# A change to a kernel

A Trainium2 kernel in raw Bass. Each change is traced through the code before it is run; then its result is given, and at the end why.

## The inputs

From the reference program:

~~~python
kernel_name = 'mk_prb_d1_jaxref_r4_11a083'
~~~

The reference program's inputs, by name, type and shape:

~~~text
L0_attn_x: float32 [16, 1024, 256]
L0_attn_Wk: float32 [256, 256]
L0_attn_bk: float32 [256]
L0_attn_Wv: float32 [256, 256]
L0_attn_bv: float32 [256]
L0_attn_Wq: float32 [256, 256]
L0_attn_bq: float32 [256]
L0_attn_Wkp: float32 [256, 256]
L0_attn_bkp: float32 [256]
L0_attn_Wqp: float32 [256, 256]
L0_attn_bqp: float32 [256]
L0_attn_phase_scale: float32 [256]
L0_attn_ln_g: float32 [256]
L0_attn_ln_b: float32 [256]
L0_attn_Wo: float32 [256, 256]
L0_attn_bo: float32 [256]
L0_ffn_Wr: float32 [8, 256]
L0_ffn_Wqkv: float32 [8, 256, 384]
L0_ffn_Wo: float32 [8, 128, 256]
~~~

## The kernel

This version passes the check below. Parts that the changes do not touch are left out, as marked.

~~~python
from contextlib import ExitStack
import numpy as np
import concourse.bass as bass
import concourse.mybir as mybir
F32 = mybir.dt.float32
F32R = mybir.dt.float32r
BF16 = mybir.dt.bfloat16
I32 = mybir.dt.int32
I16 = mybir.dt.int16
U32 = mybir.dt.uint32
ALU = mybir.AluOpType
ACT = mybir.ActivationFunctionType
AX = mybir.AxisListType
P = 128
NB, SEQ, D = 16, 1024, 256
NTOK = NB * SEQ
CH = 64
FC = D // P
HALF = 512
TPH = HALF // P
TPB = SEQ // P
UNITS = NB * (SEQ // HALF) * FC
PAIRS = UNITS - 4
HALVES = UNITS // 2
E, HP, ROT = 8, 128, 64
RH = ROT // 2
K = SEQ // 8
GROW = D + 3 * RH
QW = 3 * HP + 2
EPS = 1e-5
TWO_PI = float(2 * np.pi)
ROUND = float(1.5 * 2 ** 23)
MASKED = -1e30
SCALE = float(HP) ** -0.5
EXPERT_UNITS = NB * E
def build(nc, x, Wk, bk, Wv, bv, Wq, bq, Wkp, bkp, Wqp, bqp, phase_scale, ln_g, ln_b, Wo, bo, Wr, Wqkv, Wfo,
          rope, out):
    with ExitStack() as ctx:
        def sb(name, shape, dt=F32):
            return ctx.enter_context(nc.sbuf_tensor(name, shape, dt))
        def sem(name):
            return ctx.enter_context(nc.semaphore(name))
        xn_rows = nc.dram_tensor("xn_rows", [NTOK, GROW], F32, kind="Internal").ap()
        logit_rows = nc.dram_tensor("logit_rows", [2, NB, E, SEQ], F32, kind="Internal").ap()
        ident = sb("ident", [P, P])
        ident_bf = sb("ident_bf", [P, P], BF16)
        causal = sb("causal", [P, K], BF16)
# ... lines 48 to 113 left out
        tanh_flat = tanhs[:, :, :, :].rearrange("p s n t -> p (s n t)")
        xg = trig_flat[:, 0:8 * GROW].rearrange("p (s w) -> p s w", s=8)
        xp = trig_flat[:, 8 * GROW:8 * GROW + 4 * D].rearrange("p (s w) -> p s w", s=4)
        xg_split = w_split[:, 0, :, :, :].rearrange("p c h d -> p (c h d)").rearrange(
            "p (s h w) -> p s h w", s=2, h=2)
        qkv = retr_sq[:, :, :, :].rearrange("p s c t -> p (s c t)")[:, 0:4 * QW].rearrange("p (s w) -> p s w", s=4)
# ... lines 120 to 133 left out
        ps = [ctx.enter_context(nc.psum_tensor(f"bank{i}", [P, 512], F32)) for i in range(8)]
# ... lines 135 to 155 left out
        lg_in, exp_done, gate_step, top_step, ids_mm, ids_done, row_base_set, wr_col_done = [sem(n) for n in (
            "lg_in", "exp_done", "gate_step", "top_step", "ids_mm", "ids_done", "row_base_set",
            "wr_col_done")]
        gathered = [sem(f"gathered{i}") for i in range(8)]
        scattered = [sem(f"scattered{i}") for i in range(4)]
        (ids_in_set, ids_out_set, xg_mm, xg_hi_done, xg_lo_done, wx_hi_done, wx_lo_done, qkv_mm, turn_done, rope_done, qkv_done,
         gate_done, qkt_mm, qkt_done, score_mm, max_done, prob_done, probt_mm, probt_done, av_mm,
         av_done, xp_mm, denom_done, scale_done, xp_done) = [sem(n) for n in (
            "ids_in_set", "ids_out_set", "xg_mm", "xg_hi_done", "xg_lo_done", "wx_hi_done", "wx_lo_done", "qkv_mm", "turn_done", "rope_done",
            "qkv_done", "gate_done", "qkt_mm", "qkt_done", "score_mm", "max_done", "prob_done",
            "probt_mm", "probt_done", "av_mm", "av_done", "xp_mm", "denom_done", "scale_done", "xp_done")]
        block = ctx.enter_context(nc.Block())
        def wait(eng, s, count):
            if not isinstance(count, int) or count > 0:
                eng.wait_ge(s, count)
        def settle(eng, passed):
            eng.sem_inc(passed, 1)
        def run_steps(eng, step, begin=-4):
            for s in range(begin, 8):
                step(s // 8, s % 8, s)
            with eng.Fori(1, UNITS // 8 - 1) as k:
                for m in range(8):
                    step(k, m, None)
            for s in range(UNITS - 8, UNITS + 7):
                step(s // 8, s % 8, s)
        def has(s, lo, hi):
            return s is None or lo <= s < hi
        def run_expert_steps(eng, step):
            for i in range(-5, 8):
                step(i // 8, i % 8, i)
            with eng.Fori(1, EXPERT_UNITS // 8 - 2) as k:
                for m in range(8):
                    step(k, m, None)
            for i in range(EXPERT_UNITS - 16, EXPERT_UNITS + 3):
                step(i // 8, i % 8, i)
# ... lines 191 to 195 left out
        def _(sp):
            def load_x(b, slot, i):
                sp.dma_start(x_sb[:, slot, 2 * i:2 * i + 2], x_tiles[b][:, 2 * i:2 * i + 2]
                             ).then_inc(x_in[slot][i], 16)
            for n, w in enumerate((Wk, Wq, Wkp, Wqp, Wv, Wo)):
                sp.dma_start(w_nat[:, n], w.rearrange("(a p) d -> p a d", p=P)).then_inc(w_in, 16)
            for n, v in enumerate((bk, bq, bkp, bqp, bv, phase_scale, ln_g, ln_b)):
                sp.dma_start(vec_rows[2 * n:2 * n + 2, :], v.rearrange("(a p) -> a p", p=P)).then_inc(vec_in, 16)
            sp.dma_start(bo_row[:, :], bo.rearrange("(a n) -> a n", a=1)).then_inc(bo_in, 16)
            sp.dma_start(wr_nat[:, :], Wr).then_inc(wr_in, 16)
            for i in range(TPB // 2):
                load_x(0, 0, i)
            for slot in range(2):
                sp.dma_start(xn_sb[:, slot, :, D:GROW], rope.rearrange("(t p) d -> p t d", p=P)
                             ).then_inc(rope_in, 16)
            for i in range(TPB // 2):
                load_x(1, 1, i)
            def step(k, m, s):
                b = 2 * k + m // 4
                slot = (m // 4) % 2
                if s == UNITS:
                    for half in range(2):
                        sp.wait_ge(lg_out[half], 32 * NB)
                    sp.wait_ge(trig_done, 2 * UNITS)
                    for part, place in enumerate((lg, gate)):
                        sp.dma_start(place, logit_rows[part].rearrange("b e t -> (b e) t")).then_inc(lg_in, 16)
                if m % 4 == 1 and has(s, 0, UNITS):
                    sp.wait_ge(xn_done, 8 * b + 8)
                    if s is not None and s < 4:
                        sp.wait_ge(rope_in, 32)
                    sp.dma_start(xn_tiles[b], xn_sb[:, slot]).then_inc(xn_out[slot], 16)
                if m % 2 == 1 and has(s, 1, UNITS):
                    half = m // 2 % 2
                    sp.wait_ge(lg_copied, 4 * k + m // 2 + 1)
                    for part in range(2):
                        sp.dma_start(logit_rows[part, b][:, half * HALF:(half + 1) * HALF],
                                     lg_sb[part * E:(part + 1) * E, half, :]).then_inc(lg_out[half], 16)
                if has(s, 2, UNITS - 6):
                    xb = 2 * k + (m - 2) // 4
                    sp.wait_ge(base1_done, 8 * k + m - 1)
                    load_x(xb + 2, ((m - 2) // 4) % 2, (m - 2) % 4)
                if m % 2 == 0 and has(s, 8, UNITS + 7):
                    h_b, j = 2 * k + (m - 8) // 4, ((m - 8) // 2) % 2
                    sp.wait_ge(final_done, 4 * (4 * k + (m - 8) // 2) + 4)
                    sp.dma_start(out_tiles[h_b][:, TPH * j:TPH * j + TPH, :],
                                 base_sb[:, ((m - 8) // 4) % 2, TPH * j:TPH * j + TPH, :]).then_inc(out_out[j], 16)
            run_steps(sp, step)
            sp.wait_ge(base_done, UNITS)
            sp.dma_start(w_fo, Wfo.rearrange("e j d -> j e d")).then_inc(wfo_in, 16)
            for j in range(2):
                sp.wait_ge(xn_out[j], 16 * NB // 2)
            for e in range(E):
                sp.dma_start(w_qkv[:, e, :, 0:3 * HP], Wqkv[e].rearrange("(h p) j -> p h j", p=P)
                             ).then_inc(ffn_in, 16)
            for j in range(2):
                sp.wait_ge(out_out[j], 16 * NB)
        @block.tensor
        def _(pe):
            pe.wait_ge(pool_set, 4)
            pe.wait_ge(w_in, 16 * 6)
            for n in range(4):
                for a in range(2):
                    for c in range(2):
                        mm = pe.transpose(ps[n][:, c * D + a * P:c * D + (a + 1) * P],
                                          w_nat[:, 2 + n, a, c * P:(c + 1) * P], ident[:, :])
                mm.then_inc(wt_mm, 1)
            pe.wait_ge(vec_in, 16 * 8)
            pe.transpose(ps[4][:, 0:16], vec_rows[:, :], ident[0:16, 0:16]).then_inc(vec_mm, 1)
            pe.wait_ge(wr_in, 16)
            for c in range(2):
                mm = pe.transpose(ps[5][:, c * E:(c + 1) * E], wr_nat[:, c * P:(c + 1) * P], ident[0:E, 0:E])
            mm.then_inc(vec_mm, 1)
            pe.wait_ge(wt_done, 4)
            pe.wait_ge(vec_done, 2)
            for n in range(2):
                for c in range(2):
                    for a in range(2):
                        mm = pe.matmul(ps[n][:, c * D:(c + 1) * D], w_nat[:, n, a, c * P:(c + 1) * P],
                                       w_tr[:, n, a, :], start=(a == 0), stop=(a == 1))
                mm.then_inc(fold_mm, 1)
            for n in range(2):
                for c in range(2):
                    for a in range(2):
                        mm = pe.matmul(ps[2][:, 2 * n + c:2 * n + c + 1], w_tr[:, n, a, c * P:(c + 1) * P],
                                       vec[:, n, a:a + 1], start=(a == 0), stop=(a == 1))
            mm.then_inc(fold_mm, 1)
            pe.wait_ge(dve_set, 6)
            for c in range(2):
                mm = pe.matmul(ps[3][:, 0:D], mean_w[:, :], wo_g[:, c, :], start=(c == 0), stop=(c == 1))
            mm.then_inc(fold_mm, 1)
            pe.wait_ge(bo_in, 16)
            for c in range(2):
# ... lines 288 to 291 left out
            K_BANK, Q_BANK, TP_BANK, LG_BANK = ps[0], ps[1], ps[4], ps[5]
            def step(k, m, s):
                u = 8 * k + m
                b = 2 * k + m // 4
                j, f = (m // 2) % 2, m % 2
                slot = (m // 4) % 2
                if has(s, 0, UNITS):
                    wait(pe, lo_done, u - m % 2 + 2)
                    for n, bank, ready in ((0, K_BANK, k_mm), (1, Q_BANK, q_mm), (2, ps[2 + m % 2], v_mm)):
                        if n < 2:
                            wait(pe, tanh_done, 2 * u - 1 + n)
                        else:
                            wait(pe, bound_done, u - 1)
                        for g, (wp, part) in enumerate(((0, xn_lo), (1, xn_hi), (0, xn_hi))):
                            for c in range(2):
                                mm = pe.matmul(bank[:, :], w_split[:, n, c, wp, f * P:(f + 1) * P],
                                               part[:, j, c, :], start=(g + c == 0), stop=(g + c == 3))
                        mm.then_inc(ready, 1)
                    if m % 2 == 0:
                        wait(pe, lg_copied, 4 * k + m // 2)
                    for c in range(2):
                        mm = pe.matmul(LG_BANK[0:2 * E, :], wr_split[:, c, :, :].rearrange("p h e -> p (h e)"),
                                       (xn_lo, xn_hi)[m % 2][:, j, c, :], start=(m % 2 + c == 0),
                                       stop=(m % 2 + c == 2))
                    if m % 2 == 1:
                        mm.then_inc(lg_mm, 1)
                if has(s, -3, PAIRS + 1):
                    q, mq = u - 1, (m - 1) % 8
                    wait(pe, xn_done, 2 * q + 10)
                    wait(pe, hi_done, q + 4)
                    for t in range(2):
                        for c in range(2):
                            mm = pe.transpose(TP_BANK[:, c * D + t * P:c * D + (t + 1) * P],
                                              xn_sb[:, (mq // 4 + 1) % 2, 2 * (mq % 4) + t, c * P:(c + 1) * P],
                                              ident[:, :])
                    mm.then_inc(tp_mm, 1)
                first = m % 2 == 0
                if has(s, 4, UNITS + 4):
                    h, mh = 4 * k + (m - (4 if first else 5)) // 2, ((m - (4 if first else 5)) // 2) % 2
                    wait(pe, square_done, 2 * h + 2)
                    for t in range(0, 2) if first else range(2, 4):
                        bank = ps[6 + t % 2]
                        wait(pe, proj_done, 4 * h + t - 1)
                        for c in range(2):
                            pe.matmul(bank[:, 0:D + 1], retr[:, mh, c, t * P:(t + 1) * P], wo_c[:, c, :],
                                      start=(c == 0), stop=(c == 1))
                        for c in range(2):
                            mm = pe.matmul(bank[:, D + 1:D + 2], retr_sq[:, mh, c, t * P:(t + 1) * P],
                                           ones[:, 0:1], start=(c == 0), stop=(c == 1))
                        mm.then_inc(proj_mm, 1)
            run_steps(pe, step)
            pe.wait_ge(top_step, 64)
            pe.wait_ge(proj_done, 4 * HALVES)
            pe.transpose(ps[0][:, 0:P], picked[:, :], ident[:, :]).then_inc(ids_mm, 1)
            pe.wait_ge(ids_done, 1)
            pe.wait_ge(wfo_in, 16)
            def expert_step(k, m, i):
                n = 8 * k + m
                if has(i, 0, EXPERT_UNITS):
                    if m == 0:
                        wait(pe, wx_lo_done, k + 2 if i is None else min(k + 2, 2 * E))
                    wait(pe, xg_lo_done, n + 1)
                    row = k // 2 % 2 * 2
                    for g, (xpart, wp) in enumerate(((1, 0), (0, 1), (0, 0))):
                        for c in range(2):
                            mm = pe.matmul(ps[1][:, 0:QW], xg_split[:, m % 2, xpart, c * P:(c + 1) * P],
                                           w_cur[:, row + c, wp, :], start=(g + c == 0), stop=(g + c == 3))
                    mm.then_inc(qkv_mm, 1)
                if has(i, 1, EXPERT_UNITS + 1):
                    wait(pe, rope_done, n)
                    for t in range(2):
                        mm = pe.transpose(ps[2][:, t * K:(t + 1) * K], qkv[:, (m - 1) % 4, t * HP:(t + 1) * HP],
                                          ident[:, :])
                    mm.then_inc(qkt_mm, 1)
                if has(i, 2, EXPERT_UNITS + 2):
                    wait(pe, prob_done, n - 1)
                    pe.transpose(ps[4][:, 0:K], probs[:, m % 2, :], ident[:, :]).then_inc(probt_mm, 1)
                if has(i, 3, EXPERT_UNITS + 3):
                    wait(pe, av_done, n - 2)
                    if i is not None and i > EXPERT_UNITS:
                        wait(pe, xp_done, n - 4)
                    pe.matmul(ps[6 + (m - 3) % 2][:, 0:D], av_t[:, (m - 3) % 2, :],
                              w_fo[:, (k + (m - 3) // 8) // 2, :], start=True, stop=True).then_inc(xp_mm, 1)
                if has(i, 1, EXPERT_UNITS + 1):
                    u = (m - 1) % 2
                    wait(pe, qkt_done, n)
                    pe.matmul(ps[3][:, 0:K], qk_t[:, u, 0, :], qk_t[:, u, 1, :], start=True, stop=False)
                    pe.matmul(ps[3][:, 0:K], ident_bf[:, :], causal[:, :], start=False, stop=True
                              ).then_inc(score_mm, 1)
                if has(i, 2, EXPERT_UNITS + 2):
                    wait(pe, probt_done, n - 1)
                    pe.matmul(ps[5][:, 0:K], qkv[:, (m - 2) % 4, 2 * HP:3 * HP], probs_t[:, m % 2, :],
                              start=True, stop=True).then_inc(av_mm, 1)
                if has(i, -2, EXPERT_UNITS - 2):
                    g = (m + 2) % 8
                    wait(pe, xg_lo_done, n + 2)
                    pe.wait_ge(gathered[g], 16 * (k + (m + 2) // 8) + 16)
                    for c in range(2):
                        mm = pe.transpose(ps[0][:, c * P:(c + 1) * P], xg[:, g, c * P:(c + 1) * P], ident[:, :])
                    mm.then_inc(xg_mm, 1)
            run_expert_steps(pe, expert_step)
        @block.scalar
        def _(act):
            nc.scalar.preload_act_table_set("silu_and_others")
            for n in range(4):
                act.wait_ge(wt_mm, n + 1)
                nc.scalar.activation(w_tr[:, n], ps[n][:, :].rearrange("p (c d) -> p c d", c=2), ACT.Copy
                                     ).then_inc(wt_done, 1)
            act.wait_ge(vec_mm, 1)
            nc.scalar.activation(vec[:, :, :], ps[4][:, 0:16].rearrange("p (n a) -> p n a", a=2), ACT.Copy
                                 ).then_inc(vec_done, 1)
            act.wait_ge(vec_mm, 2)
            nc.scalar.activation(wr_t[:, :, :], ps[5][:, 0:2 * E].rearrange("p (c e) -> p c e", c=2), ACT.Copy
                                 ).then_inc(vec_done, 1)
            for n in range(2):
                act.wait_ge(fold_mm, n + 1)
                nc.scalar.activation(w_split[:, n, :, 0, :], ps[n][:, :].rearrange("p (c d) -> p c d", c=2),
                                     ACT.Copy).then_inc(w_hi_done, 1)
            def step(k, m, s):
                u = 8 * k + m
                b = 2 * k + m // 4
                f, slot = m % 2, (m // 4) % 2
                q, mq = u - 1, (m - 1) % 8
                if s == UNITS + 2:
                    nc.scalar.preload_act_table_set("exp_and_others")
                    act.wait_ge(gate_step, 1)
                    nc.scalar.activation(gate, lg, ACT.Exp, scale=-1.0).then_inc(exp_done, 1)
                if has(s, -3, PAIRS + 1):
                    qslot = (mq // 4 + 1) % 2
                    if mq % 4 == 0:
                        wait(act, xn_out[qslot], 16 * (k + ((m - 1) // 4 + 1) // 2))
                    wait(act, base1_done, u - 4)
                    wait(act, shift_done, q + 5)
                    for t in range(2):
                        nc.scalar.activation(xn_sb[:, qslot, 2 * (mq % 4) + t, 0:D],
                                             x_sb[:, qslot, 2 * (mq % 4) + t, :], ACT.Identity,
                                             bias=shift[:, mq % 2, t:t + 1], scale=rstd[:, mq % 2, t:t + 1]
                                             ).then_inc(xn_done, 1)
                if has(s, 0, UNITS):
                    wait(act, frac_done, u - 1)
                    for n, (bank, ready) in enumerate(((ps[0], k_mm), (ps[1], q_mm))):
                        act.wait_ge(ready, u + 1)
                        nc.scalar.activation(tanhs[:, m % 2, n, :], bank[:, :], ACT.Tanh,
                                             bias=kq_bias[:, n, f:f + 1]).then_inc(tanh_done, 1)
                if has(s, 1, UNITS + 1):
                    p = (m - 1) % 2
                    wait(act, frac_done, u)
                    wait(act, turned_done, u - 2)
                    nc.scalar.activation(frac_abs[:, p], frac[:, p], ACT.Abs).then_inc(abs_done, 1)
                    nc.scalar.activation(trig[:, p, 1], frac[:, p], ACT.Sin, scale=TWO_PI).then_inc(trig_done, 1)
                    wait(act, abs_done, u)
                    nc.scalar.activation(trig[:, p, 0], frac_abs[:, p], ACT.Sin, scale=-TWO_PI,
                                         bias=halfpi[:, 0:1]).then_inc(trig_done, 1)
                if has(s, 2, UNITS + 2):
                    wait(act, retr_done, u - 1)
                    wait(act, proj_mm, 4 * (4 * k + (m - 2) // 2) - 4)
                    r = ((m - 2) // 2) % 2
                    nc.scalar.activation(retr_sq[:, r, f, :], retr[:, r, f, :], ACT.Square
                                         ).then_inc(square_done, 1)
                first = m % 2 == 0
                if has(s, 4, UNITS + 4):
                    h, mh = 4 * k + (m - (4 if first else 5)) // 2, ((m - (4 if first else 5)) // 2) % 2
                    wait(act, final_done, 4 * h - (6 if first else 4))
                    for t in range(0, 2) if first else range(2, 4):
                        wait(act, proj_mm, 4 * h + t + 1)
                        nc.scalar.activation(proj[:, mh, t, :], ps[6 + t % 2][:, 0:D + 2], ACT.Copy
                                             ).then_inc(proj_done, 1)
                if m % 2 == 1 and has(s, 1, UNITS):
                    wait(act, lg_mm, 4 * k + m // 2 + 1)
                    wait(act, lg_out[m // 2 % 2], 32 * b)
                    nc.scalar.activation(lg_sb[:, m // 2 % 2, :], ps[5][0:2 * E, :], ACT.Copy
                                         ).then_inc(lg_copied, 1)
                if has(s, -3, PAIRS + 1):
                    wait(act, tp_mm, q + 5)
                    wait(act, lo_done, q + 3)
                    both = ps[4][:, :].rearrange("p (c d) -> p c d", c=2)
                    nc.scalar.activation(xn_stage[:, mq % 2], both, ACT.Copy).then_inc(stage_done, 1)
                    nc.scalar.activation(xn_hi[:, mq // 2 % 2, :, mq % 2 * D:(mq % 2 + 1) * D], both, ACT.Copy
                                         ).then_inc(hi_done, 1)
            run_steps(act, step)
            def expert_step(k, m, i):
                n = 8 * k + m
                if has(i, 0, EXPERT_UNITS):
                    wait(act, qkv_mm, n + 1)
                    nc.scalar.activation(qkv[:, m % 4, :], ps[1][:, 0:QW], ACT.Copy).then_inc(qkv_done, 1)
                if has(i, 2, EXPERT_UNITS + 2):
                    wait(act, probt_mm, n - 1)
                    nc.scalar.activation(probs_t[:, m % 2, :], ps[4][:, 0:K], ACT.Copy).then_inc(probt_done, 1)
                if has(i, 1, EXPERT_UNITS + 1):
                    mp = (m - 1) % 4
                    wait(act, max_done, n)
                    nc.scalar.activation(probs[:, mp % 2, :], ps[3][:, 0:K], ACT.Exp, scale=SCALE,
                                         bias=neg_max[:, mp % 2:mp % 2 + 1], accum_out=row_sum[:, mp:mp + 1]
                                         ).then_inc(prob_done, 1)
                    wait(act, qkv_done, n)
                    nc.scalar.activation(gate_e[:, mp:mp + 1], qkv[:, mp, 3 * HP:3 * HP + 1], ACT.Exp, scale=-1.0
                                         ).then_inc(gate_done, 1)
                if has(i, 2, EXPERT_UNITS + 2):
                    wait(act, av_mm, n - 1)
                    nc.scalar.activation(av_t[:, m % 2, :], ps[5][:, 0:K], ACT.Copy).then_inc(av_done, 1)
                if has(i, -2, EXPERT_UNITS - 2):
                    wait(act, xg_mm, n + 3)
                    nc.scalar.activation(xg_split[:, m % 2, 0, :], ps[0][:, 0:D], ACT.Copy).then_inc(xg_hi_done, 1)
                if m == 1 and has(i, 0, EXPERT_UNITS - 16):
                    split_hi(k + 2)
            def split_hi(r):
                nc.scalar.activation(w_cur[:, r % 4, 0, :], w_rows[:, r, :], ACT.Copy
                                     ).then_inc(wx_hi_done, 1)
            act.wait_ge(ffn_in, 16 * E)
            act.wait_ge(wr_col_done, 2)
            act.wait_ge(v_mm, UNITS)
            act.wait_ge(lg_mm, 2 * NB)
            split_hi(0)
            split_hi(1)
            act.wait_ge(ids_done, 1)
            run_expert_steps(act, expert_step)
        @block.vector
        def _(dve):
            nc.vector.memset(ones[:, :], 1.0).then_inc(dve_set, 1)
            nc.vector.memset(mean_w[:, :], 1.0 / D).then_inc(dve_set, 1)
            nc.vector.memset(halfpi[:, :], float(np.pi / 2))
            nc.vector.memset(power[:, :], -0.5)
            nc.vector.memset(restart[:, :], 1.0).then_inc(bn_done, 1)
            nc.vector.memset(wo_c[:, :, D:D + 1], 1.0)
            dve.wait_ge(bn_done, 1)
            nc.vector.memset(restart[:, :].rearrange("p (n c) -> p n c", c=CH)[:, :, 0:1], 0.0
                             ).then_inc(bn_done, 1)
            BN0 = 2
            def step(k, m, s):
                u = 8 * k + m
                f = m % 2
                has_pair, has_unit, had_unit = has(s, -4, PAIRS), has(s, 0, UNITS), has(s, 1, UNITS + 1)
                has_stats = m % 2 == 0 and has(s, 6, UNITS + 5)
                first = m % 2 == 1
                has_final = has(s, 7, UNITS + 7)
                slot = (m // 4 + 1) % 2
                p = (m - 1) % 2
                if s == UNITS + 2:
                    dve.wait_ge(lg_in, 32)
                    nc.vector.tensor_tensor(lg, lg, gate, ALU.add).then_inc(gate_step, 1)
                if s == UNITS + 3:
                    dve.wait_ge(base_done, UNITS)
                    dve.wait_ge(exp_done, 1)
                    nc.vector.tensor_scalar(gate, gate, 1.0, None, ALU.add).then_inc(gate_step, 1)
                    dve.wait_ge(gate_step, 2)
                    nc.vector.reciprocal(gate2, gate).then_inc(gate_step, 1)
                both = tanhs[:, m % 2].rearrange("p n t -> p (n t)")
                def final(t):
                    mf = m - (7 if first else 8)
                    mh = (mf // 2) % 2
                    row = base_sb[:, (mf // 4) % 2, TPH * mh + t, :]
                    nc.vector.scalar_tensor_tensor(out=row, in0=proj[:, mh, t, 0:D],
                                                   scalar=rstd2[:, mh, t:t + 1], in1=row,
                                                   op0=ALU.mult, op1=ALU.add).then_inc(final_done, 1)
                if has_pair:
                    wait(dve, x_in[slot][m % 4], 16 * (k + (m // 4 + 1) // 2) + 16)
                    for t in range(2):
                        nc.vector.bn_stats(bn[:, m % 2, t, :], x_sb[:, slot, 2 * (m % 4) + t, :]).then_inc(bn_done, 1)
                if has_unit:
                    if s == 1:
                        wait(dve, frac_done, 1)
# ... lines 553 to 561 left out
                if has_unit:
                    wait(dve, trig_done, 2 * u - 2)
                    dve.wait_ge(whole_done, u + 1)
                    nc.vector.scalar_tensor_tensor(
                        out=frac[:, m % 2].rearrange("p n t -> p (n t)"), in0=both, scalar=turns[:, f:f + 1],
                        in1=whole[:, :].bitcast(I16).rearrange("p (t w) -> p t w", w=2)[:, :, 0],
                        op0=ALU.mult, op1=ALU.subtract).then_inc(frac_done, 1)
                if has_final:
                    if first:
# ... lines 571 to 586 left out
                if has_stats:
                    wait(dve, msq_done, h + 1)
                    nc.vector.scalar_tensor_tensor(out=var2[:, :], in0=total_sq, scalar=1.0 / D, in1=m_sq[:, :],
                                                   op0=ALU.mult, op1=ALU.subtract).then_inc(var_done, 1)
                if had_unit:
                    wait(dve, bound_done, u)
# ... lines 593 to 619 left out
            def as_f32(ap):
                return ap.bitcast(F32)
# ... lines 622 to 624 left out
            dve.wait_ge(split_done, 2)
            nc.vector.tensor_tensor(w_split[:, 2, :, 1, :], w_tr[:, 2], as_f32(w_split[:, 2, :, 0, :]), ALU.subtract
                                    ).then_inc(split_done, 1)
            nc.vector.tensor_tensor(wr_split[:, :, 1, :], wr_t[:, :, :], as_f32(wr_split[:, :, 0, :]), ALU.subtract
                                    ).then_inc(split_done, 1)
            for n in range(2):
                dve.wait_ge(w_hi_done, n + 1)
                nc.vector.tensor_tensor(w_split[:, n, :, 1, :], ps[n][:, :].rearrange("p (c d) -> p c d", c=2),
                                        as_f32(w_split[:, n, :, 0, :]), ALU.subtract).then_inc(split_done, 1)
            dve.wait_ge(fold_mm, 3)
            nc.vector.tensor_tensor(kq_bias[:, :, :], ps[2][:, 0:4].rearrange("p (n c) -> p n c", n=2),
                                    vec[:, 2:4, :], ALU.add).then_inc(fold_done, 1)
            dve.wait_ge(fold_mm, 4)
            nc.vector.tensor_tensor(wo_c[:, :, 0:D], wo_g[:, :, :],
                                    ps[3][:, 0:D].unsqueeze(1).to_broadcast([P, 2, D]), ALU.subtract
                                    ).then_inc(fold_done, 1)
            dve.wait_ge(fold_mm, 5)
            nc.vector.tensor_copy(const_row[:, :], ps[6][:, 0:D]).then_inc(fold_done, 1)
            dve.wait_ge(fold_done, 3)
            run_steps(dve, step, 0)
            dve.wait_ge(gate_step, 3)
            steps = 0
            def top_rounds(values, replaced_by, keep):
                nonlocal steps
                for r in range(K // 8):
                    eight = picked[:, 8 * r:8 * r + 8] if keep else top8[:, r % 2, :]
                    nc.vector.max(eight, values).then_inc(top_step, 1)
                    steps += 1
                    dve.wait_ge(top_step, steps)
                    nc.vector.match_replace(values, eight, values, replaced_by).then_inc(top_step, 1)
                    steps += 1
                    dve.wait_ge(top_step, steps)
            top_rounds(gate2, -1.0, False)
            dve.wait_ge(row_base_set, 2)
            nc.vector.tensor_copy(back, back_i).then_inc(gate_step, 1)
            dve.wait_ge(gate_step, 4)
            nc.vector.scalar_tensor_tensor(out=rank_key, in0=gate2, scalar=0.0, in1=back, op0=ALU.is_lt,
                                           op1=ALU.mult).then_inc(gate_step, 1)
            dve.wait_ge(gate_step, 5)
            top_rounds(rank_key, 0.0, True)
            for j in range(2):
                dve.wait_ge(xn_out[j], 16 * NB // 2)
            for half in range(2):
                nc.vector.tensor_copy(w_qkv[:, :, :, 3 * HP + half:3 * HP + half + 1].rearrange("p e c o -> p e (c o)"),
                                      wr_t[:, :, :].rearrange("p c e -> p e c")).then_inc(wr_col_done, 1)
            def split_lo(r):
                wait(dve, wx_hi_done, r + 1)
                here = r % 4
                nc.vector.tensor_tensor(w_cur[:, here, 1, :], w_rows[:, r, :], w_cur[:, here, 0, :].bitcast(F32),
                                        ALU.subtract).then_inc(wx_lo_done, 1)
            dve.wait_ge(ffn_in, 16 * E)
            dve.wait_ge(wr_col_done, 2)
            split_lo(0)
            split_lo(1)
            dve.wait_ge(ids_mm, 1)
            by_expert = "p (e b) -> p e b"
            nc.vector.tensor_tensor(row_ids[:, :].rearrange(by_expert, e=E),
                                    row_base[:, :].rearrange(by_expert, e=E),
                                    ps[0][:, 0:P].rearrange("p (b e) -> p e b", e=E), ALU.subtract
                                    ).then_inc(ids_done, 1)
            def expert_step(k, m, i):
                n = 8 * k + m
                if has(i, 1, EXPERT_UNITS + 1):
                    wait(dve, qkt_mm, n)
                    nc.vector.tensor_copy(qk_t[:, (m - 1) % 2], ps[2][:, 0:2 * K].rearrange("p (t k) -> p t k", t=2)
                                          ).then_inc(qkt_done, 1)
                if has(i, 0, EXPERT_UNITS):
                    heads = qkv[:, m % 4, 0:2 * HP]
                    rotated = heads.rearrange("p (t h r) -> p t h r", t=2, r=RH)[:, :, 0:2, :]
                    row = xg[:, m, :]
                    cos = row[:, D:D + RH].unsqueeze(1).unsqueeze(1).to_broadcast([P, 2, 2, RH])
                    wait(dve, qkv_done, n + 1)
                    nc.vector.tensor_tensor(turn_a[:, m % 2], rotated, cos, ALU.mult).then_inc(turn_done, 1)
                    for h in range(2):
                        sin = row[:, D + (1 + h) * RH:D + (2 + h) * RH].unsqueeze(1).to_broadcast([P, 2, RH])
                        nc.vector.tensor_tensor(turn_b[:, m % 2, :, h, :], rotated[:, :, 1 - h, :], sin, ALU.mult
                                                ).then_inc(turn_done, 1)
                if has(i, -1, EXPERT_UNITS - 1):
                    wait(dve, xg_hi_done, n + 2)
                    here = xg_split[:, (m + 1) % 2]
                    nc.vector.tensor_tensor(here[:, 1, :], ps[0][:, 0:D], here[:, 0, :].bitcast(F32), ALU.subtract
                                            ).then_inc(xg_lo_done, 1)
                if m == 3 and has(i, 0, EXPERT_UNITS - 16):
                    split_lo(k + 2)
                if has(i, 0, EXPERT_UNITS):
                    dve.wait_ge(turn_done, 3 * n + 3)
                    nc.vector.tensor_tensor(
                        heads.rearrange("p (t j) -> p t j", t=2)[:, :, 0:ROT], turn_a[:, m % 2].rearrange("p t h r -> p t (h r)"),
                        turn_b[:, m % 2].rearrange("p t h r -> p t (h r)"), ALU.add).then_inc(rope_done, 1)
                if has(i, 1, EXPERT_UNITS + 1):
                    u = (m - 1) % 2
                    wait(dve, score_mm, n)
                    nc.vector.tensor_scalar(scratch_s[:, :], ps[3][:, 0:K], -SCALE, None, ALU.mult, ALU.min,
                                            accum_out=neg_max[:, u:u + 1]).then_inc(max_done, 1)
                if has(i, 3, EXPERT_UNITS + 3):
                    u = (m - 3) % 4
                    wait(dve, gate_done, n - 2)
                    nc.vector.scalar_tensor_tensor(out=denom[:, :], in0=gate_e[:, u:u + 1], scalar=1.0,
                                                   in1=row_sum[:, u:u + 1], op0=ALU.add, op1=ALU.mult
                                                   ).then_inc(denom_done, 1)
                    wait(dve, denom_done, n - 2)
                    nc.vector.reciprocal(row_scale[:, u % 2:u % 2 + 1], denom[:, :]).then_inc(scale_done, 1)
                    wait(dve, scattered[u], 16 * (2 * k + (m - 3) // 4))
                    wait(dve, xp_mm, n - 2)
                    wait(dve, scale_done, n - 2)
                    nc.vector.tensor_scalar(xp[:, u, :], ps[6 + u % 2][:, 0:D], row_scale[:, u % 2:u % 2 + 1], None,
                                            ALU.mult).then_inc(xp_done, 1)
            run_expert_steps(dve, expert_step)
        @block.gpsimd
        def _(pool):
            nc.gpsimd.memset(ident[:, :], 0.0).then_inc(pool_set, 1)
            nc.gpsimd.memset(causal[:, :], 0.0).then_inc(pool_set, 1)
            pool.wait_ge(pool_set, 2)
            nc.gpsimd.affine_select(out=ident[:, :], in_=ident[:, :], compare_op=ALU.not_equal, fill=1.0, base=0,
                                    pattern=[[-1, P]], channel_multiplier=1).then_inc(pool_set, 1)
            nc.gpsimd.affine_select(out=causal[:, :], in_=causal[:, :], compare_op=ALU.is_ge, fill=MASKED, base=0,
                                    pattern=[[-1, K]], channel_multiplier=1).then_inc(pool_set, 1)
            pool.wait_ge(pool_set, 4)
            nc.gpsimd.tensor_copy(ident_bf[:, :], ident[:, :]).then_inc(pool_set, 1)
            nc.gpsimd.iota(row_base[:, :], pattern=[[0, E], [SEQ, NB]], base=SEQ, channel_multiplier=0
                           ).then_inc(row_base_set, 1)
            pool.wait_ge(bn_done, 2)
            def step(k, m, s):
                u = 8 * k + m
                if has(s, -2, PAIRS + 2):
                    mq = (m - 2) % 8
                    wait(pool, hi_done, u + 3)
                    place = (slice(None), mq // 2 % 2, slice(None), slice(mq % 2 * D, (mq % 2 + 1) * D))
                    nc.gpsimd.tensor_tensor(xn_lo[place], xn_stage[:, mq % 2], xn_hi[place].bitcast(F32),
                                            ALU.subtract).then_inc(lo_done, 1)
                if has(s, -4, PAIRS):
                    wait(pool, mv_done, 2 * u + 10)
                    wait(pool, xn_done, 2 * u + 6)
                    settle(pool, pool_passed)
                    nc.gpsimd.tensor_scalar(ve[:, m % 2, :], mv[:, m % 2, :, 1], EPS, None, ALU.add).then_inc(ve_done, 1)
                    nc.gpsimd.tensor_scalar(neg_mean[:, m % 2, :], mv[:, m % 2, :, 0], -1.0, None, ALU.mult
                                            ).then_inc(ve_done, 1)
                    pool.wait_ge(ve_done, 2 * u + 10)
                    nc.gpsimd.tensor_tensor(rstd[:, m % 2, :], ve[:, m % 2, :], power[:, 0:2], ALU.pow
                                            ).then_inc(rstd_done, 1)
                    pool.wait_ge(rstd_done, u + 5)
                    nc.gpsimd.tensor_tensor(shift[:, m % 2, :], neg_mean[:, m % 2, :], rstd[:, m % 2, :], ALU.mult
                                            ).then_inc(shift_done, 1)
                if has(s, 2, UNITS + 2):
                    b, slot, i = 2 * k + (m - 2) // 4, ((m - 2) // 4) % 2, (m - 2) % 4
                    if i == 0:
                        wait(pool, xn_done, 8 * b + 8)
                    if i % 2 == 0:
                        wait(pool, out_out[i // 2], 16 * (b - 1))
                    tiles = base_sb[:, slot, 2 * i:2 * i + 2]
                    nc.gpsimd.tensor_tensor(tiles, x_sb[:, slot, 2 * i:2 * i + 2],
                                            xn_sb[:, slot, 2 * i:2 * i + 2, 0:D], ALU.add).then_inc(base1_done, 1)
                    wait(pool, base1_done, u - 1)
                    if s == 2:
                        pool.wait_ge(fold_done, 3)
                    nc.gpsimd.tensor_tensor(tiles, tiles, const_row[:, :].unsqueeze(1).to_broadcast([P, 2, D]),
                                            ALU.add).then_inc(base_done, 1)
                if has(s, 1, UNITS + 1):
                    wait(pool, turned_done, u)
                    wait(pool, proj_mm, 4 * (4 * k + (m - 1) // 2) - 4)
                    nc.gpsimd.tensor_tensor(retr[:, (m - 1) // 2 % 2, (m - 1) % 2, :], turned[(m - 1) % 2][:, 0, :],
                                            turned[(m - 1) % 2][:, 1, :], ALU.add).then_inc(retr_done, 1)
                if m % 2 == 0 and has(s, 6, UNITS + 5):
                    h, mh = 4 * k + (m - 6) // 2, ((m - 6) // 2) % 2
                    wait(pool, var2e_done, h + 1)
# ... lines 790 to 798 left out
            def expert_step(k, m, i):
                n = 8 * k + m
                if has(i, -5, EXPERT_UNITS - 5):
                    g = (m + 5) % 8
                    if m % 4 == 0 or i == -5:
                        count = 4 - m % 4 if i is None else min(4 - m % 4, EXPERT_UNITS - 5 - i)
                        wait(pool, xg_mm, n + 1)
                        nc.gpsimd.tensor_copy(ids_in[:, m:m + count], row_ids[:, bass.ds(n + 5, count)]
                                              ).then_inc(ids_in_set, 1)
# ... lines 808 to 810 left out
                    nc.gpsimd.indirect_dma_start(
                        out=xg[:, g, :], out_offset=None, in_=xn_rows,
                        in_offset=bass.IndirectOffsetOnAxis(ap=ids_in[:, m:m + 1].bitcast(U32), axis=0)
                    ).then_inc(gathered[g], 16)
                if has(i, 3, EXPERT_UNITS + 3):
                    g = (m - 3) % 4
# ... lines 817 to 832 left out
def rope_rows():
    inv_freq = (1.0 / np.float32(10000.0) ** (np.arange(RH, dtype=np.float32) * np.float32(2.0) / np.float32(ROT))
                ).astype(np.float32)
    angle = np.arange(SEQ, dtype=np.float32)[:, None] * inv_freq
    cos, sin = np.cos(angle), np.sin(angle)
    return np.ascontiguousarray(np.concatenate([cos, -sin, sin], axis=1).astype(np.float32))
_INS = ["L0_attn_x", "L0_attn_Wk", "L0_attn_bk", "L0_attn_Wv", "L0_attn_bv", "L0_attn_Wq", "L0_attn_bq",
        "L0_attn_Wkp", "L0_attn_bkp", "L0_attn_Wqp", "L0_attn_bqp", "L0_attn_phase_scale", "L0_attn_ln_g",
        "L0_attn_ln_b", "L0_attn_Wo", "L0_attn_bo", "L0_ffn_Wr", "L0_ffn_Wqkv", "L0_ffn_Wo"]
def kernel(**inputs):
# ... lines 843 to 846 left out
    for name in _INS:
        a = np.ascontiguousarray(inputs[name])
        arrays[f"in_{name}"] = a
        args.append(nc.dram_tensor(f"in_{name}", a.shape, mybir.dt.from_np(a.dtype), kind="ExternalInput").ap())
    arrays["rope_rows"] = rope_rows()
    args.append(nc.dram_tensor("rope_rows", [SEQ, 3 * RH], F32, kind="ExternalInput").ap())
    args.append(nc.dram_tensor("out_x", [NB, SEQ, D], F32, kind="ExternalOutput").ap())
# ... lines 854 to 857 left out
~~~

## The check

Each version is built for the chip and then run in the instruction-level simulator with its race detector on. The run must end, and the outputs must be finite and agree with the reference within bounds. A version can fail by a data race, a semaphore race, a deadlock, NaN or inf, wrong values, a read of memory that it has not written, or a refusal by the build. The simulator fills memory that was never written with NaN and refuses most reads of bytes that still belong to an earlier tile.

## Change 1, to the kernel above

~~~diff
--- before.py
+++ after.py
@@ -372,6 +372,13 @@
                         wait(pe, xp_done, n - 4)
                     pe.matmul(ps[6 + (m - 3) % 2][:, 0:D], av_t[:, (m - 3) % 2, :],
                               w_fo[:, (k + (m - 3) // 8) // 2, :], start=True, stop=True).then_inc(xp_mm, 1)
+                if has(i, -2, EXPERT_UNITS - 2):
+                    g = (m + 2) % 8
+                    wait(pe, xg_lo_done, n + 2)
+                    pe.wait_ge(gathered[g], 16 * (k + (m + 2) // 8) + 16)
+                    for c in range(2):
+                        mm = pe.transpose(ps[0][:, c * P:(c + 1) * P], xg[:, g, c * P:(c + 1) * P], ident[:, :])
+                    mm.then_inc(xg_mm, 1)
                 if has(i, 1, EXPERT_UNITS + 1):
                     u = (m - 1) % 2
                     wait(pe, qkt_done, n)
@@ -382,13 +389,6 @@
                     wait(pe, probt_done, n - 1)
                     pe.matmul(ps[5][:, 0:K], qkv[:, (m - 2) % 4, 2 * HP:3 * HP], probs_t[:, m % 2, :],
                               start=True, stop=True).then_inc(av_mm, 1)
-                if has(i, -2, EXPERT_UNITS - 2):
-                    g = (m + 2) % 8
-                    wait(pe, xg_lo_done, n + 2)
-                    pe.wait_ge(gathered[g], 16 * (k + (m + 2) // 8) + 16)
-                    for c in range(2):
-                        mm = pe.transpose(ps[0][:, c * P:(c + 1) * P], xg[:, g, c * P:(c + 1) * P], ident[:, :])
-                    mm.then_inc(xg_mm, 1)
             run_expert_steps(pe, expert_step)
         @block.scalar
         def _(act):
@@ -477,6 +477,9 @@
                 if has(i, 2, EXPERT_UNITS + 2):
                     wait(act, probt_mm, n - 1)
                     nc.scalar.activation(probs_t[:, m % 2, :], ps[4][:, 0:K], ACT.Copy).then_inc(probt_done, 1)
+                if has(i, -2, EXPERT_UNITS - 2):
+                    wait(act, xg_mm, n + 3)
+                    nc.scalar.activation(xg_split[:, m % 2, 0, :], ps[0][:, 0:D], ACT.Copy).then_inc(xg_hi_done, 1)
                 if has(i, 1, EXPERT_UNITS + 1):
                     mp = (m - 1) % 4
                     wait(act, max_done, n)
@@ -489,9 +492,6 @@
                 if has(i, 2, EXPERT_UNITS + 2):
                     wait(act, av_mm, n - 1)
                     nc.scalar.activation(av_t[:, m % 2, :], ps[5][:, 0:K], ACT.Copy).then_inc(av_done, 1)
-                if has(i, -2, EXPERT_UNITS - 2):
-                    wait(act, xg_mm, n + 3)
-                    nc.scalar.activation(xg_split[:, m % 2, 0, :], ps[0][:, 0:D], ACT.Copy).then_inc(xg_hi_done, 1)
                 if m == 1 and has(i, 0, EXPERT_UNITS - 16):
                     split_hi(k + 2)
             def split_hi(r):
@@ -699,14 +699,6 @@
                         sin = row[:, D + (1 + h) * RH:D + (2 + h) * RH].unsqueeze(1).to_broadcast([P, 2, RH])
                         nc.vector.tensor_tensor(turn_b[:, m % 2, :, h, :], rotated[:, :, 1 - h, :], sin, ALU.mult
                                                 ).then_inc(turn_done, 1)
-                if has(i, -1, EXPERT_UNITS - 1):
-                    wait(dve, xg_hi_done, n + 2)
-                    here = xg_split[:, (m + 1) % 2]
-                    nc.vector.tensor_tensor(here[:, 1, :], ps[0][:, 0:D], here[:, 0, :].bitcast(F32), ALU.subtract
-                                            ).then_inc(xg_lo_done, 1)
-                if m == 3 and has(i, 0, EXPERT_UNITS - 16):
-                    split_lo(k + 2)
-                if has(i, 0, EXPERT_UNITS):
                     dve.wait_ge(turn_done, 3 * n + 3)
                     nc.vector.tensor_tensor(
                         heads.rearrange("p (t j) -> p t j", t=2)[:, :, 0:ROT], turn_a[:, m % 2].rearrange("p t h r -> p t (h r)"),
@@ -716,12 +708,21 @@
                     wait(dve, score_mm, n)
                     nc.vector.tensor_scalar(scratch_s[:, :], ps[3][:, 0:K], -SCALE, None, ALU.mult, ALU.min,
                                             accum_out=neg_max[:, u:u + 1]).then_inc(max_done, 1)
-                if has(i, 3, EXPERT_UNITS + 3):
+                has_out = has(i, 3, EXPERT_UNITS + 3)
+                if has_out:
                     u = (m - 3) % 4
                     wait(dve, gate_done, n - 2)
                     nc.vector.scalar_tensor_tensor(out=denom[:, :], in0=gate_e[:, u:u + 1], scalar=1.0,
                                                    in1=row_sum[:, u:u + 1], op0=ALU.add, op1=ALU.mult
                                                    ).then_inc(denom_done, 1)
+                if has(i, -2, EXPERT_UNITS - 2):
+                    wait(dve, xg_hi_done, n + 3)
+                    here = xg_split[:, m % 2]
+                    nc.vector.tensor_tensor(here[:, 1, :], ps[0][:, 0:D], here[:, 0, :].bitcast(F32), ALU.subtract
+                                            ).then_inc(xg_lo_done, 1)
+                if m == 3 and has(i, 0, EXPERT_UNITS - 16):
+                    split_lo(k + 2)
+                if has_out:
                     wait(dve, denom_done, n - 2)
                     nc.vector.reciprocal(row_scale[:, u % 2:u % 2 + 1], denom[:, :]).then_inc(scale_done, 1)
                     wait(dve, scattered[u], 16 * (2 * k + (m - 3) // 4))
~~~

### Trace

1. Hunks in order.
   - PE: the `xg` transpose into `ps[0]` (unit n+2, `xg_mm`) moves ahead of the score and AV matmuls.
   - ACT, two hunks: the `xg_split[:, m % 2, 0]` copy (`xg_hi_done`) moves ahead of the Exp.
   - DVE: the low-part subtract (`xg_lo_done`) leaves its place between the turns and the rope add. It becomes unit n+2 instead of n+1, placed after `denom`. `split_lo(k + 2)` moves with it, and `has_out` is split around both.

2. Are index and count right for the moved subtract? Unit j's hi copy raises `xg_hi_done` to j+1. At step n the unit is n+2, so `wait(dve, xg_hi_done, n + 3)` matches. The slot is (n+2)%2 = `m % 2`. Range -2..125 gives units 0..127: 128 increments, as before. First trip: i=-2, k=-1, m=6, n=-2, wait for 1. Middle: n=40, unit 42, wait 43. Last: n=125, wait 128. These agree.

3. Can the engines block each other? In step n, PE runs qkv n, qkt n-1, probt n-2, xp n-3, xg n+2, score n-1, AV n-2. The xg transpose needs `xg_lo_done` n+2, given in DVE step n-1. Score needs DVE's first copy of step n, which needs only `qkt_mm`. ACT hi needs `xg_mm`; Exp needs `max_done` from DVE after score; DVE's subtract needs ACT hi, which precedes Exp. No cycle appears in the printed lines.

4. Is `ps[0]` safe? Transpose n+2 waits for subtract n+1, itself after hi n+1. Hi n+2 waits for `xg_mm` n+3, and subtract n+2 waits for hi n+2. Writers and both readers alternate through waits.

5. Is `xg_split[m % 2]` overwritten under qkv matmul n? ACT passes `wait(act, qkv_mm, n + 1)` at the top of step n before hi n+2, and the DVE write follows `xg_hi_done`. That closes it. For `w_cur`, `split_hi(k + 2)` still follows `qkv_mm` at m=1, and `split_lo` waits for `wx_hi_done`.

6. What else did the old place of the subtract give? The qkv matmul writes `ps[1][:, 0:QW]`; ACT reads it with `qkv[:, m % 4, :], ps[1][:, 0:QW]`, raising `qkv_done`. Before matmul n may write, copy n-1 must have read. PE has no wait on `qkv_done`; its only wait there is `wait(pe, xg_lo_done, n + 1)`. Before the change, subtract n ran in DVE step n-1, after `wait(dve, qkv_done, n)` for the turns, so the wait covered copy n-1. Now subtract n runs in DVE step n-2, behind `qkv_done` n-1 only. Does another wait cover copy n-1?

7. Steady state: in step n-1 PE's AV matmul waits for `probt_done` n-2. That increment comes from ACT's `probs_t` copy in step n-1, queued after the qkv copy of step n-1. The Trainium skill (PSUM page) calls the ScalarE queue strict FIFO, and this is the path for n=3 and above. Those trips look covered if ACT completes in that order.

8. The first trips lack it: AV has `has(i, 2, ...)`. By hand:
   - PE step 0: qkv 0 needs `xg_lo_done` 1; then transpose of unit 2 needs `xg_lo_done` 2 and `gathered[2]` 16.
   - PE step 1: qkv 1 needs `xg_lo_done` 2 and nothing more (m is not 0).
   - `xg_lo_done` reaches 2 in DVE step -1 (unit 1), before DVE reaches any `qkv_done` wait.
   - ACT step 0: copy 0 waits `qkv_mm` 1, then reads `ps[1]`.
   
   Thus copy 0 and matmul 1 both follow matmul 0, with no edge from the copy to matmul 1. At n=2, `xg_lo_done` 3 comes from DVE step 0, behind `qkv_done` 1 only. PE step 1 adds `rope_done` 1 and `qkt_done` 1, both also ahead of `qkv_done` 2. Copy 1 against matmul 2 is open too.

9. Might a hidden line close it? Lines 808-810 hold Pool's statements ahead of the gather. The gather of unit 2 is issued in Pool step -3 into a slot with no earlier expert unit; those lines are unseen, and no printed line ties it to `qkv_done`. The printed PE block has no other wait that covers copy 0 before matmul 1 or copy 1 before matmul 2. The PSUM page also says a TensorE write beside a ScalarE read in one bank and quadrant is a collision, so order must come from a semaphore.

10. The remaining moves: `ps[3]` and `ps[2]` keep their waits. `u` for `has_out` is set after the max block and not overwritten by the subtract, so the later `u % 2` is right. Operands are unchanged in kind.

11. Weighing: counts and slots are sound and no cycle is visible. The lost protection of `ps[1]` at units 1 and 2 is met on the first expert steps on every schedule as an unordered pair. Wrong values would only be its possible consequence. Forecast: the race detector reports PE writing bank 1 against ACT reading it.

Verdict before the run: it fails with a data race (chance of passing: 5 in 100).

### Result

The version failed with a data race.

~~~text
PsumBankConflict: PSUM bank conflict (core 0): Activation READ(bank1) and the earlier PE WRITE(bank1) both use PSUM bank 1, partitions 0-31, and nothing orders them: the earlier instruction is PE instruction #2107 and engine Activation is only synchronized with PE instructions through #2099.
Prior Instruction I-1580 :  PE Matmult out=[dt.float32@bank1_set:[[512, 128], [1, 386]]] in=[dt.float32r@xn_split_set+772:[[4096, 128], [1, 386]], dt.float32r@w_split_set+640:[[3072, 128], [1, 128]]] start_tensor_calc=False stop_tensor_calc=True tile_size=(128, 128) tile_position=(0, 0)  update:S[qkv_mm]++1
Current Instruction I-3212 : ACT Activation wait:S[qkv_mm]>=1 out=[dt.float32@retr_sq_set:[[2048, 128], [1, 386]]] in=[dt.float32@bank1_set:[[512, 128], [1, 386]], 0, 1, 0] func=ActivationFunctionType.Copy  update:S[qkv_done]++1
~~~

## Trying a fix

Step 8 found it: ACT I-3212 is copy 0 (`qkv_mm` >= 1), PE I-1580 closes matmul 1 in bank 1, and #2107 lies past the synchronized #2099. Matmul n must wait for `qkv_done` n, directly before its first write, covering every trip.

~~~diff
--- before.py
+++ after.py
@@ -352,4 +352,5 @@
                         wait(pe, wx_lo_done, k + 2 if i is None else min(k + 2, 2 * E))
                     wait(pe, xg_lo_done, n + 1)
+                    wait(pe, qkv_done, n)
                     row = k // 2 % 2 * 2
                     for g, (xpart, wp) in enumerate(((1, 0), (0, 1), (0, 0))):
~~~

Count n means copies 0 to n-1 have read `ps[1]`; at n=0 the helper emits nothing. Copy n-1 heads ACT step n-1 and needs only `qkv_mm` n and earlier steps, so no cycle appears. `ps[2]` and `ps[6]`/`ps[7]` stay ordered through `rope_done`, `ps[3]` through `prob_done`. The risk is the reuse of `xg` slots: a left-out Pool wait could have leaned on the subtract's old place. A pass is still the likelier result. Chance of passing: 84 in 100.

The patched version passed the check.

The patched version passed, though it was not run on a chip. The wait cures the race and keeps every move of the change. From n=3 it repeats order that step 7 finds through `probt_done`, provided ACT completes in order. The forecast's `rope_done` holds for `ps[6]`/`ps[7]` up to i=128; beyond that the code uses `wait(pe, xp_done, n - 4)`. Its worry about a left-out Pool wait was a guess, and the pass shows no such fault.

## Why change 1 failed

The deciding rule is in the Trainium skill's PSUM page: a TensorE write and a ScalarE read of one bank and quadrant must be ordered.

Before the change, `xg_lo_done` carried that order. Subtract n ran in DVE step n-1, behind the turns' wait for `qkv_done` n.

A chip would be exposed too: the page reports `PSUM_COLLISION` and wrong read data when the two overlap (overlap here not run).

The trace in hindsight. The forecast of the trace was right. Steps 6 and 8 decided it: step 6 found the order that the moved subtract no longer carried, and step 8 found the pair that the message names. Step 6's "only wait" passes over `wait(pe, wx_lo_done, ...)` at m == 0, which step 8 allows for with "m is not 0". Step 9 left lines 808-810 open; the result shows that they do not order this pair. The second open pair, copy 1 against matmul 2, is not named by the message; the patched version closes it with the same wait.

To carry over. When a block that raises a semaphore is moved earlier on its engine, list every wait that it no longer follows and check which consumers relied on that semaphore for those too. Check every trip, the first trips included, where later pipeline stages have not yet added their waits.
